# A change to a kernel

A Trainium2 kernel in raw Bass. Each change is traced through the code before it is run; then its result is given, and at the end why.

## The inputs

From the reference program:

~~~python
kernel_name = 'mk_seq_postln_d1_jaxref_r4_4b3da6'
~~~

The reference program's inputs, by name, type and shape:

~~~text
L0_attn_x: float32 [8, 512, 256]
L0_attn_Wq: float32 [256, 256]
L0_attn_bq: float32 [256]
L0_attn_Wk: float32 [256, 256]
L0_attn_bk: float32 [256]
L0_attn_Wv: float32 [256, 256]
L0_attn_bv: float32 [256]
L0_attn_Wg: float32 [256, 256]
L0_attn_bg: float32 [256]
L0_attn_Wo: float32 [256, 256]
L0_attn_bo: float32 [256]
L0_ffn_gate_w: float32 [16, 256]
L0_ffn_w1: float32 [16, 256, 128]
L0_ffn_w2: float32 [16, 128, 256]
L0_ffn_w3: float32 [16, 256, 128]
L0_ffn_ws1: float32 [256, 256]
L0_ffn_ws2: float32 [256, 256]
L0_ffn_ws3: float32 [256, 256]
~~~

## The kernel

This version passes the check below. Parts that the changes do not touch are left out, as marked.

~~~python
from contextlib import ExitStack
import concourse.bass as bass
from concourse import mybir
F32 = mybir.dt.float32
HI = mybir.dt.float16
LO = mybir.dt.bfloat16
U32 = mybir.dt.uint32
I32 = mybir.dt.int32
ALU = mybir.AluOpType
ACT = mybir.ActivationFunctionType
AX_X = mybir.AxisListType.X
P = 128
PLAN_STEPS = 12
LN_EPS = 1e-5
HDIM = 16
GROUPS = 4
TOP_GROUPS = 2
TOP_K = 4
TAKEN = -1.0
FILLER = -2.0
GATING_STEPS = 15
def attention_and_experts(nc: bass.Bass, x, Wq, bq, Wk, bk, Wv, bv, Wg, bg, Wo, bo,
                          gate_w, w1, w2, w3, ws1, ws2, ws3, plan_consts, out):
    NB, S, D = x.shape
    KC = D // P
    TT = S // P
    E, _, INTER = w1.shape
    SHARED = ws1.shape[1] // INTER
    NCH = SHARED + E
    PAIRS = NCH // 2
    WAVES = 2
    WB = NB // WAVES
    WT = WB * TT
    TILES = WT * TOP_K + E
    NPAIR = TILES // 2
    RING = 4
    GROUPS_OF_PAIRS = NPAIR // RING
    NS = SHARED * NB
    FILL_ROWS = 512
    FILLS = TILES * P // FILL_ROWS
    FILLS_PER_BATCH = 8
    assert (P, KC, TT, E, INTER, SHARED) == (128, 2, 4, 16, 128, 2) and NPAIR == RING * GROUPS_OF_PAIRS
    assert NB == 8 and WAVES == 2 and PAIRS == 9 and S == 512 and GROUPS_OF_PAIRS == 2 * WB + 2
    assert WAVES * FILLS == 5 * FILLS_PER_BATCH and TILES * P == FILLS * FILL_ROWS
    W13 = 2 * KC * INTER
    WCOLS = W13 + D
    EG = E // GROUPS
    xs_dram = [nc.dram_tensor(f"expert_in{w}", (TILES * P, D), F32, kind="Internal").ap() for w in range(WAVES)]
    ys_dram = [nc.dram_tensor(f"expert_out{w}", (TILES * P, D), F32, kind="Internal").ap() for w in range(WAVES)]
    with ExitStack() as ctx:
        def sb(name, shape, dt=F32):
            return ctx.enter_context(nc.sbuf_tensor(name, shape, dt))
        def bank(name):
            return ctx.enter_context(nc.psum_tensor(name, [P, 512], F32))
        def sem(name):
            return ctx.enter_context(nc.semaphore(name))
# ... lines 57 to 64 left out
        we_hi = sb("we_hi", [P, NCH, WCOLS], HI)
        we_lo = sb("we_lo", [P, NCH, WCOLS], LO)
# ... lines 67 to 107 left out
        marked = sb("marked", [P, TT, E + 8 - TOP_K])
        sel_all = sb("sel_all", [P, NB, TT, E], HI)
        c_all = sb("c_all", [P, NB, TT, E])
        plan_sb = sb("plan_sb", [P, P + E * E + WT + TILES])
        before_f = plan_sb[:, 0:P]
        earlier_e = plan_sb[:, P:P + E * E].rearrange("p (e f) -> p e f", e=E)
        starts = plan_sb[:, P + E * E:P + E * E + WT]
        tile_no = plan_sb[:, P + E * E + WT:]
        before = sb("before", [P, P], HI)
        ones = sb("ones", [P, P], HI)
        prefix = sb("prefix", [P, (WT + 1) * E])
        work = stage[:, :, :].rearrange("p s n -> p (s n)")
        n_tiles = sb("n_tiles", [P, E])
        first_tile = sb("first_tile", [P, E])
        tiles_end = sb("tiles_end", [P, E])
        first_slot = sb("first_slot", [P, E])
        slot_of = sb("slot_of", [P, WT, E])
        slot8 = sb("slot8", [P, WT, 8])
        slots = [sb(f"slots{w}", [P, WT, TOP_K], U32) for w in range(WAVES)]
        c_of_slot = [sb(f"c_of_slot{w}", [P, WT, TOP_K]) for w in range(WAVES)]
        tile_expert_f = sb("tile_expert_f", [1, TILES])
        tile_chunk = sb("tile_chunk", [1, WAVES * TILES, 1], I32)
        a_hi = [sb(f"a_hi{i}", [P, S], HI) for i in range(2)]
        a_lo = [sb(f"a_lo{i}", [P, S], LO) for i in range(2)]
        xsT_hi = [sb(f"xsT_hi{i}", [P, KC, 2 * P], HI) for i in range(2)]
        xsT_lo = [sb(f"xsT_lo{i}", [P, KC, 2 * P], LO) for i in range(2)]
        aT_hi = [sb(f"aT_hi{i}", [P, 2 * P], HI) for i in range(2)]
        aT_lo = [sb(f"aT_lo{i}", [P, 2 * P], LO) for i in range(2)]
# ... lines 136 to 146 left out
        h_banks = [[bank("h1_even"), bank("h3_even")], [bank("h1_odd"), bank("h3_odd")]]
        kv_bank = h_banks[0]
        qg_bank = h_banks[1]
        y_bank = [bank("y0"), bank("y1")]
# ... lines 151 to 176 left out
        c_ready, counted, plan_copied, plan_step = sem("c_ready"), sem("counted"), sem("plan_copied"), sem("plan_step")
        count_consts_ready, slots_ready = sem("count_consts_ready"), sem("slots_ready")
        experts_ready, c_of_slot_ready, weight_step = sem("experts_ready"), sem("c_of_slot_ready"), sem("weight_step")
# ... lines 180 to 182 left out
        ys_ready, ys_copied, combined = sem("ys_ready"), sem("ys_copied"), sem("combined")
# ... lines 184 to 187 left out
        def stage_sources(m):
            if isinstance(m, int) and m == 0:
                return [(ws1[:, s * INTER:(s + 1) * INTER], ws3[:, s * INTER:(s + 1) * INTER],
                         ws2[s * INTER:(s + 1) * INTER, :]) for s in range(SHARED)]
            return [(w1[2 * m - 2 + s], w3[2 * m - 2 + s], w2[2 * m - 2 + s]) for s in range(2)]
        def late(i, n):
            return not isinstance(i, int) or i >= n
        block = ctx.enter_context(nc.Block())
        @block.sync
        def _(sp):
            def load_x(b):
                sp.dma_start(x_in[:, :, :], x[b].rearrange("(t p) d -> p t d", p=P)).then_inc(x_loaded, 16)
            def load_stage(m):
                for s, (a1, a3, a2) in enumerate(stage_sources(m)):
                    for k, src in enumerate((a1, a3)):
                        dst = stage[:, s, 0:W13].rearrange("p (c k i) -> p c k i", c=KC, k=2)[:, :, k, :]
                        sp.dma_start(dst,
                                     src.rearrange("(c p) i -> p c i", p=P)).then_inc(stage_loaded, 16)
                    sp.dma_start(stage[:, s, W13:], a2).then_inc(stage_loaded, 16)
            load_x(0)
            for k, w in enumerate((Wk, Wv, Wq, Wg)):
                sp.dma_start(wa_stage[:, :, k * D:(k + 1) * D],
                             w.rearrange("(c p) n -> p c n", p=P)).then_inc(wa_loaded, 16)
            sp.dma_start(b_kv[:, 0:D], bk.partition_broadcast(P)).then_inc(small_loaded, 16)
            sp.dma_start(b_kv[:, D:], bv.partition_broadcast(P)).then_inc(small_loaded, 16)
            sp.dma_start(b_o[:, :], bo.partition_broadcast(P)).then_inc(small_loaded, 16)
            sp.dma_start(wo_sb[:, :, :], Wo.rearrange("(c p) n -> p c n", p=P)).then_inc(small_loaded, 16)
            sp.dma_start(gw_sb[:, :], gate_w).then_inc(small_loaded, 16)
            sp.dma_start(plan_sb[:, :], plan_consts).then_inc(small_loaded, 16)
            load_stage(0)
            xs_fill = [x_.rearrange("(n p r) d -> n p (r d)", p=P, r=FILL_ROWS // P) for x_ in xs_dram]
            xs_pairs = [x_.rearrange("(g t p) d -> g p t d", t=2, p=P) for x_ in xs_dram]
            ys_pairs = [y_.rearrange("(g t p) d -> g p t d", t=2, p=P) for y_ in ys_dram]
            def fill(i):
                w = i // FILLS
                sp.dma_start(xs_fill[w][i % FILLS], zeros).then_inc(zero_filled[w], 16)
            def next_x(b):
                sp.wait_ge(x_biased, b)
                load_x(b)
            def next_stage(m):
                sp.wait_ge(we_lo_ready, m)
                load_stage(m)
            next_x(1)
            sp.wait_ge(zeros_ready, 1)
            next_stage(1)
            next_x(2)
            for i in range(FILLS_PER_BATCH):
                fill(i)
            for b in range(1, 5):
                next_stage(2 * b)
                next_x(b + 2)
                for i in range(FILLS_PER_BATCH):
                    fill(FILLS_PER_BATCH * b + i)
                if 2 * b + 1 < PAIRS:
                    next_stage(2 * b + 1)
            next_x(NB - 1)
            def load_xs(w, p, r, first=False):
                if not first:
                    sp.wait_ge(xs_transposed, NPAIR * w + p - RING + 1)
                sp.dma_start(xs[r][:, :, :], xs_pairs[w][p]).then_inc(xs_loaded[r], 16)
            def store_ys(w, p, r):
                sp.wait_ge(ys_copied, NPAIR * w + p + 1)
                sp.dma_start(ys_pairs[w][p], ys[r][:, :, :]).then_inc(ys_stored[r], 16)
            def store_out(b):
                sp.wait_ge(out_ready, b + 1)
                sp.dma_start(out[b].rearrange("(t p) d -> p t d", p=P), o_sb[:, :, :]).then_inc(out_stored, 16)
            def group(w, q):
                for r in range(RING):
                    load_xs(w, RING * (q + 1) + r, r)
                    store_ys(w, RING * q + r, r)
            last = GROUPS_OF_PAIRS - 1
            for b in range(WB):
                sp.wait_ge(dispatched[b], 16 * TT * TOP_K)
            sp.wait_ge(kv_summed, NB)
            for r in range(RING):
                load_xs(0, r, r, first=True)
            with sp.Fori(0, last) as q:
                group(0, q)
            for b in range(WB, NB):
                sp.wait_ge(dispatched[b], 16 * TT * TOP_K)
            for r in range(RING):
                load_xs(1, r, r)
# ... lines 270 to 274 left out
                group(1, 2 * b + 2)
                group(1, 2 * b + 3)
            store_out(WB - 2)
            group(1, last - 1)
            for r in range(RING):
                store_ys(1, RING * last + r, r)
            with sp.Fori(WB - 1, NB) as b:
                store_out(b)
            sp.wait_ge(out_stored, 16 * NB)
        @block.gpsimd
        def _(pool):
# ... lines 286 to 306 left out
            pool.wait_ge(small_loaded, 16 * 8)
            def rstd_of(ln):
                pool.wait_ge(mv_ready, ln + 1)
                pool.tensor_tensor(var_eps[:, :], mv[:, :, 1], eps[:, :], ALU.add).then_inc(var_eps_ready, 1)
                pool.wait_ge(var_eps_ready, ln + 1)
                pool.tensor_tensor(rstd[:, :], var_eps[:, :], minus_half[:, :], ALU.pow).then_inc(rstd_ready, 1)
            def split_lo(m):
                pool.wait_ge(we_hi_ready, m + 1)
                for s in range(2):
                    c = 2 * m + s
                    last = pool.tensor_tensor(we_lo[:, c, :], stage[:, s, :], we_hi[:, c, :], ALU.subtract)
                last.then_inc(we_lo_ready, 1)
# ... lines 319 to 330 left out
            def dispatch(rows):
                for k, j in rows:
                    b, w = k // TT, k // WT
                    if k % WT == 0 and j == 0:
                        pool.wait_ge(slots_ready, w + 1)
                        pool.wait_ge(x1_kept, WB * (w + 1))
                        pool.wait_ge(zero_filled[w], 16 * FILLS)
                    pool.indirect_dma_start(xs_dram[w], bass.IndirectOffsetOnAxis(ap=slots[w][:, k % WT, j:j + 1], axis=0),
                                            x_all[:, b, k % TT, :], None).then_inc(dispatched[b], 16)
            def gather(k):
                w, i = k // WT, k % RING
                if k >= RING:
                    pool.wait_ge(combined, TOP_K * (k - RING + 1))
                for j in range(TOP_K):
                    pool.indirect_dma_start(y_got[i][:, j, :], None, ys_dram[w],
                                            bass.IndirectOffsetOnAxis(ap=slots[w][:, k % WT, j:j + 1], axis=0)
                                            ).then_inc(y_gathered[i], 16)
# ... lines 348 to 359 left out
            for w in range(WAVES):
                for r in range(RING):
                    pool.wait_ge(ys_stored[r], 16 * GROUPS_OF_PAIRS * (w + 1))
                for b in range(WB * w, WB * (w + 1)):
                    gather(TT * b)
                    gather(TT * b + 1)
                    if b > 0:
                        rstd_of(NB + b - 1)
                    gather(TT * b + 2)
                    gather(TT * b + 3)
            rstd_of(2 * NB - 1)
        @block.scalar
        def _(act):
            act.dma_start(b_q[:, :], bq.rearrange("(c p) -> p c", p=P), allow_slow_non_contiguous=True).then_inc(small_loaded, 16)
            act.dma_start(b_g[:, :], bg.rearrange("(c p) -> p c", p=P), allow_slow_non_contiguous=True).then_inc(small_loaded, 16)
            def xt_hi(b):
                for c in range(KC):
                    act.wait_ge(x_transposed, KC * b + c + 1)
                    act.activation(xT_hi[:, c, b, :], t_bank[c][:, :], ACT.Copy).then_inc(xt_hi_ready, 1)
            def x1t_hi(b):
                for c in range(KC):
                    act.wait_ge(x1_transposed, KC * b + c + 1)
                    act.activation(xT_hi[:, c, b, :], t_bank[c][:, :], ACT.Copy).then_inc(x1t_hi_ready, 1)
            def keep_x1(b):
                act.wait_ge(x1_ready, b + 1)
                act.activation(x_all[:, b, :, :], x1_sb[:, :, :], ACT.Copy).then_inc(x1_kept, 1)
            def split_hi(m):
                act.wait_ge(stage_loaded, 16 * 6 * (m + 1))
                act.activation(we_hi[:, 2 * m, :], stage[:, 0, :], ACT.Copy)
                act.activation(we_hi[:, 2 * m + 1, :], stage[:, 1, :], ACT.Copy).then_inc(we_hi_ready, 1)
            def routing_exp(b):
                act.wait_ge(gating_step, GATING_STEPS * b + 2)
                act.activation(r_exp[:, :, :], r_sub[:, :, :], ACT.Exp).then_inc(r_exp_ready, 1)
            def batch(b, prev, prev2, nxt, pairs=()):
                if prev2:
                    routing_exp(b - 2)
# ... lines 396 to 400 left out
                def q_relu(c):
                    act.wait_ge(q_projected, KC * b + c + 1)
                    if prev:
                        act.wait_ge(attended, KC * b)
                    act.activation(q_fm[:, c, :], qg_bank[c][:, :], ACT.Relu, bias=b_q[:, c:c + 1]).then_inc(q_relu_ready, 1)
                def q_expo(c):
                    act.wait_ge(q_min_ready, KC * b + c + 1)
                    act.wait_ge(q_relu_ready, KC * b + c + 1)
                    act.activation(q_min[:, c, :], q_min[:, c, :], ACT.Exp).then_inc(q_exp_ready, 1)
# ... lines 410 to 460 left out
            def xst_hi(g, r):
                act.wait_ge(xs_transposed, g + 1)
                if late(g, 2):
                    act.wait_ge(h_ready, g - 1)
                act.activation(xsT_hi[r % 2][:, :, :], t_bank[r % 2][:, :].rearrange("p (c n) -> p c n", c=KC),
                               ACT.Copy).then_inc(xst_hi_ready, 1)
            def ys_copy(g, r, group):
                act.wait_ge(ys_ready, g + 1)
                if late(group, 1):
                    act.wait_ge(ys_stored[r], 16 * group)
                act.activation(ys[r][:, :, :], y_bank[r % 2][:, :].rearrange("p (t d) -> p t d", t=2),
                               ACT.Copy).then_inc(ys_copied, 1)
# ... lines 473 to 483 left out
            def group(q, last=False):
                for r in range(RING):
                    pair(RING * q + r, r, not (last and r == RING - 1))
                    if r > 0:
                        ys_copy(RING * q + r - 1, r - 1, q)
                    elif late(q, 1):
                        ys_copy(RING * q - 1, RING - 1, q - 1)
# ... lines 491 to 503 left out
        def _(dve):
            def xt_lo(b):
                for c in range(KC):
                    dve.wait_ge(xt_hi_ready, KC * b + c + 1)
                    dve.tensor_tensor(xT_lo[:, c, b, :], t_bank[c][:, :], xT_hi[:, c, b, :],
                                      ALU.subtract).then_inc(xt_lo_ready, 1)
            def x1t_lo(b):
                for c in range(KC):
                    dve.wait_ge(x1t_hi_ready, KC * b + c + 1)
                    dve.tensor_tensor(xT_lo[:, c, b, :], t_bank[c][:, :], xT_hi[:, c, b, :],
                                      ALU.subtract).then_inc(x1t_lo_ready, 1)
            def kv_bias(b, t, prev):
                dve.wait_ge(kv_projected, TT * b + t + 1)
                if prev:
                    dve.wait_ge(kv_summed, b)
                dve.tensor_tensor(kv[:, t, :], kv_bank[t % 2][:, :], b_kv[:, :], ALU.add).then_inc(kv_biased, 1)
            def apply_gate(b, has_prev):
                for c in range(KC):
                    dve.wait_ge(attended, KC * b + c + 1)
                    dve.wait_ge(gate_ready, KC * b + c + 1)
                    if has_prev:
                        dve.wait_ge(wo_projected, 2 * b)
                    dve.tensor_tensor(gated[:, c, :], y_bank[c][:, :], gate[:, c, :], ALU.mult).then_inc(gated_ready, 1)
            def norm_stats(rows, ln):
                for t in range(TT):
                    last = dve.bn_stats(bn[:, t, :], rows(t))
                last.then_inc(bn_ready, 1)
                dve.wait_ge(bn_ready, ln + 1)
                dve.memset(wait_pad[:, :], 0.0)
                for t in range(TT):
                    last = dve.bn_aggr(mv[:, t, :], bn[:, t, :])
                last.then_inc(mv_ready, 1)
            def x1_rows(t):
                return x1_sb[:, t, :]
            def x_plus_bias(b):
                dve.wait_ge(x_transposed, KC * (b + 1))
                dve.tensor_tensor(x_all[:, b, :, :], x_in[:, :, :],
                                  b_o[:, :].unsqueeze(1).to_broadcast([P, TT, D]), ALU.add).then_inc(x_biased, 1)
            def normalize(rows, outs, ln, done):
                dve.wait_ge(rstd_ready, ln + 1)
                for t in range(TT):
                    last = dve.tensor_scalar(outs(t), rows(t), mv[:, t, 0:1], rstd[:, t:t + 1],
                                             ALU.subtract, ALU.mult)
                last.then_inc(done, 1)
# ... lines 548 to 559 left out
            def routing_head(b):
                at = GATING_STEPS * b
                logits = t_bank[1][:, 0:TT * E].rearrange("p (t e) -> p t e", t=TT)
                per_tile = [P, TT, E]
                dve.wait_ge(logits_ready, b + 1)
                dve.tensor_reduce(r_max[:, :], logits, AX_X, ALU.max).then_inc(gating_step, 1)
                dve.wait_ge(gating_step, at + 1)
                dve.tensor_tensor(r_sub[:, :, :], logits, r_max[:, :].unsqueeze(2).to_broadcast(per_tile),
                                  ALU.subtract).then_inc(gating_step, 1)
            def routing_tail(b):
# ... lines 570 to 593 left out
                dve.wait_ge(gating_step, at + 10)
                dve.tensor_scalar(g_sel[:, :, :], g_rank[:, :, :], float(TOP_GROUPS), None, ALU.is_lt).then_inc(gating_step, 1)
                dve.wait_ge(gating_step, at + 11)
                dve.tensor_tensor(masked[:, :, 0:E].rearrange("p t (g e) -> p t g e", g=GROUPS), grouped,
                                  g_sel[:, :, :].unsqueeze(3).to_broadcast([P, TT, GROUPS, EG]),
                                  ALU.mult).then_inc(gating_step, 1)
                dve.wait_ge(gating_step, at + 12)
                dve.memset(wait_pad[:, :], 0.0)
# ... lines 602 to 604 left out
                dve.wait_ge(gating_step, at + 13)
                dve.memset(top8[:, :, TOP_K:], FILLER).then_inc(gating_step, 1)
                dve.wait_ge(gating_step, at + 14)
                dve.memset(wait_pad[:, :], 0.0)
# ... lines 609 to 613 left out
                dve.scalar_tensor_tensor(c_all[:, b, :, :], marked[:, :, 0:E], TAKEN, score[:, :, :],
                                         ALU.is_equal, ALU.mult).then_inc(c_ready, 1)
            def plan_copy(w):
                dve.wait_ge(counted, w + 1)
                dve.tensor_copy(prefix[:, :], t_bank[0][:, 0:(WT + 1) * E]).then_inc(plan_copied, 1)
            def plan_slots(w):
                at = PLAN_STEPS * w
                by_tile = [P, WT, E]
                total = prefix[:, WT * E:]
                over = work[:, 0:E * WT].rearrange("p (e j) -> p e j", e=E)
                ahead = work[:, 0:E * E].rearrange("p (e f) -> p e f", e=E)
                dve.wait_ge(plan_copied, w + 1)
                dve.wait_ge(we_lo_ready, PAIRS)
                dve.tensor_tensor(over, total.unsqueeze(2).to_broadcast([P, E, WT]),
                                  starts.unsqueeze(1).to_broadcast([P, E, WT]), ALU.is_gt).then_inc(plan_step, 1)
                dve.wait_ge(plan_step, at + 1)
                dve.tensor_reduce(n_tiles[:, :], over, AX_X, ALU.add).then_inc(plan_step, 1)
                dve.wait_ge(plan_step, at + 2)
                dve.tensor_tensor(ahead, n_tiles[:, :].unsqueeze(1).to_broadcast([P, E, E]), earlier_e,
                                  ALU.mult).then_inc(plan_step, 1)
                dve.wait_ge(plan_step, at + 3)
                dve.tensor_reduce(first_tile[:, :], ahead, AX_X, ALU.add).then_inc(plan_step, 1)
                dve.wait_ge(plan_step, at + 4)
                dve.tensor_scalar(first_slot[:, :], first_tile[:, :], float(P), 1.0, ALU.mult, ALU.add).then_inc(plan_step, 1)
                dve.wait_ge(plan_step, at + 5)
                dve.tensor_tensor(slot_of[:, :, :], prefix[:, 0:WT * E].rearrange("p (t e) -> p t e", t=WT),
                                  first_slot[:, :].unsqueeze(1).to_broadcast(by_tile), ALU.add).then_inc(plan_step, 1)
                dve.wait_ge(plan_step, at + 6)
                dve.tensor_tensor(slot_of[:, :, :], slot_of[:, :, :],
                                  sel_all[:, WB * w:WB * (w + 1), :, :].rearrange("p b t e -> p (b t) e"),
                                  ALU.mult).then_inc(plan_step, 1)
                dve.wait_ge(plan_step, at + 7)
                for t in range(WT):
                    last = dve.max(slot8[:, t, :], slot_of[:, t, :])
                last.then_inc(plan_step, 1)
                dve.wait_ge(plan_step, at + 8)
                dve.tensor_scalar(slots[w][:, :, :], slot8[:, :, 0:TOP_K], 1.0, None, ALU.subtract).then_inc(slots_ready, 1)
            def plan_experts(w):
                at = PLAN_STEPS * w
                ended = work[0:1, 0:TILES * E].rearrange("p (t e) -> p t e", t=TILES)
                dve.tensor_tensor(tiles_end[:, :], first_tile[:, :], n_tiles[:, :], ALU.add).then_inc(plan_step, 1)
                dve.wait_ge(plan_step, at + 9)
                dve.tensor_tensor(ended, tile_no[0:1, :].unsqueeze(2).to_broadcast([1, TILES, E]),
                                  tiles_end[0:1, :].unsqueeze(1).to_broadcast([1, TILES, E]), ALU.is_ge).then_inc(plan_step, 1)
                dve.wait_ge(plan_step, at + 10)
                dve.tensor_reduce(tile_expert_f[:, :], ended, AX_X, ALU.add).then_inc(plan_step, 1)
                dve.wait_ge(plan_step, at + 11)
                dve.tensor_scalar(tile_expert_f[:, :], tile_expert_f[:, :], float(E - 1), float(SHARED),
                                  ALU.min, ALU.add).then_inc(plan_step, 1)
                dve.wait_ge(plan_step, at + 12)
                dve.tensor_copy(tile_chunk[:, TILES * w:TILES * (w + 1), 0], tile_expert_f[:, :]).then_inc(experts_ready, 1)
            def plan_weights(w):
                at = PLAN_STEPS * w
                for h in range(2):
                    rows = slice(WT // 2 * h, WT // 2 * (h + 1))
                    tiles = c_all[:, WB * w + WB // 2 * h:WB * w + WB // 2 * (h + 1), :, :].rearrange("p b t e -> p (b t) e")
                    by_slot = [P, WT // 2, TOP_K, E]
                    match = work[:, 0:WT // 2 * TOP_K * E].rearrange("p (t k e) -> p t k e", t=WT // 2, k=TOP_K)
                    if h == 1:
                        dve.wait_ge(c_of_slot_ready, 2 * w + 1)
                    else:
                        dve.wait_ge(experts_ready, w + 1)
                    dve.tensor_tensor(match, slot_of[:, rows, :].unsqueeze(2).to_broadcast(by_slot),
                                      slot8[:, rows, 0:TOP_K].unsqueeze(3).to_broadcast(by_slot),
                                      ALU.is_equal).then_inc(weight_step, 1)
                    dve.wait_ge(weight_step, 4 * w + 2 * h + 1)
                    dve.tensor_tensor(match, match, tiles.unsqueeze(2).to_broadcast(by_slot), ALU.mult).then_inc(weight_step, 1)
                    dve.wait_ge(weight_step, 4 * w + 2 * h + 2)
                    dve.tensor_reduce(c_of_slot[w][:, rows, :], match, AX_X, ALU.add).then_inc(c_of_slot_ready, 1)
            def batch(b, prev, prev2, nxt, plan=None):
                if prev:
# ... lines 685 to 704 left out
                def q_minimum(c):
                    dve.wait_ge(q_relu_ready, KC * b + c + 1)
                    if prev:
                        dve.wait_ge(q_ready, KC * b)
                    dve.tensor_scalar(q_min[:, c, :], qg_bank[c][:, :], b_q[:, c:c + 1], 0.0,
                                      ALU.add, ALU.min).then_inc(q_min_ready, 1)
# ... lines 711 to 751 left out
            def shared_hidden(g, par):
                dve.wait_ge(silu_ready, g + 1)
                dve.wait_ge(h3_ready, g + 1)
                if late(g, 1):
                    dve.wait_ge(a_lo_ready, g)
                dve.tensor_tensor(a_act[:, :], h_banks[par][1][:, :], s_act[:, :], ALU.mult).then_inc(a_ready, 1)
                dve.wait_ge(a_hi_ready, g + 1)
                dve.tensor_tensor(a_lo[par][:, :], a_act[:, :], a_hi[par][:, :], ALU.subtract).then_inc(a_lo_ready, 1)
# ... lines 760 to 790 left out
            def xst_lo(g, r):
                dve.wait_ge(xst_hi_ready, g + 1)
                dve.tensor_tensor(xsT_lo[r % 2][:, :, :], t_bank[r % 2][:, :].rearrange("p (c n) -> p c n", c=KC),
                                  xsT_hi[r % 2][:, :, :], ALU.subtract).then_inc(xst_lo_ready, 1)
            def pair(g, r, ahead=True):
                if ahead:
                    xst_lo(g + 1, r + 1)
                dve.wait_ge(pair_silu_ready, g + 1)
                if late(g, 1):
                    dve.wait_ge(at_lo_ready, g)
                dve.tensor_tensor(a_pair[:, :], h_banks[r % 2][0][:, 2 * P:], s_pair[:, :], ALU.mult).then_inc(pair_a_ready, 1)
                dve.wait_ge(at_hi_ready, g + 1)
                dve.tensor_tensor(aT_lo[r % 2][:, :], a_pair[:, :], aT_hi[r % 2][:, :], ALU.subtract).then_inc(at_lo_ready, 1)
            def combine(w, b, t):
                for j in range(TOP_K):
                    if j == 0:
                        dve.wait_ge(y_gathered[t], 16 * TOP_K * (b + 1))
                    if late(b, 1) or t > 0 or j > 0:
                        dve.wait_ge(combined, TOP_K * (TT * b + t) + j)
                    weight = c_of_slot[w][:, TT * (b - WB * w) + t, j:j + 1]
                    dve.scalar_tensor_tensor(x_all[:, b, t, :], y_got[t][:, j, :], weight, x_all[:, b, t, :],
                                             ALU.mult, ALU.add).then_inc(combined, 1)
            def final_stats(b):
                dve.wait_ge(combined, TOP_K * TT * (b + 1))
                dve.memset(wait_pad[:, :], 0.0)
                norm_stats(lambda t: x_all[:, b, t, :], NB + b)
            def final_norm(b):
                if late(b, 1):
                    dve.wait_ge(out_stored, 16 * b)
                normalize(lambda t: x_all[:, b, t, :], lambda t: o_sb[:, t, :], NB + b, out_ready)
            def group(q, adds=(), norm=None, stats=None, last=False):
                for r in range(RING):
                    pair(RING * q + r, r, not (last and r == RING - 1))
                    if adds and r % 2 == 1:
                        combine(0, *adds[r // 2])
                if norm is not None:
                    final_norm(norm)
                if stats is not None:
                    final_stats(stats)
# ... lines 830 to 838 left out
            with dve.Fori(1, WB) as b:
                group(q1 + 1 + 2 * b, [(b, 0), (b, 1)], norm=b - 1)
                group(q1 + 2 + 2 * b, [(b, 2), (b, 3)], stats=b)
            group(WAVES * q1 - 1, norm=WB - 1, last=True)
            plan_weights(1)
            dve.wait_ge(c_of_slot_ready, 4)
            tiles = [(b, t) for b in range(WB, NB) for t in range(TT)]
# ... lines 846 to 868 left out
        def _(pe):
            def product(dst, sta_hi, sta_lo, mov_hi, mov_lo, start, stop):
                pe.matmul(dst, sta_hi, mov_hi, start=start, stop=False)
                pe.matmul(dst, sta_hi, mov_lo, start=False, stop=False)
                return pe.matmul(dst, sta_lo, mov_hi, start=False, stop=stop)
            def transpose_x(src, done):
                for c in range(KC):
                    for t in range(TT):
                        last = pe.transpose(t_bank[c][:, t * P:(t + 1) * P], src[:, t, c * P:(c + 1) * P],
                                            ident[:, :])
                    last.then_inc(done, 1)
# ... lines 880 to 889 left out
            def project_features(b, m, col, done):
                cols = slice(col + m * P, col + (m + 1) * P)
                for c in range(KC):
                    last = product(qg_bank[m][:, :], wa_hi[:, c, cols], wa_lo[:, c, cols],
                                   xT_hi[:, c, b, :], xT_lo[:, c, b, :], c == 0, c == KC - 1)
                last.then_inc(done, 1)
            def project_out(b):
                for h in range(2):
                    pe.wait_ge(gated_ready, KC * (b + 1))
                    for t in range(2 * h, 2 * h + 2):
                        for c in range(KC):
                            last = pe.matmul(y_bank[h][:, (t % 2) * D:(t % 2 + 1) * D],
                                             gated[:, c, t * P:(t + 1) * P], wo_sb[:, c, :],
                                             start=c == 0, stop=c == KC - 1)
                    last.then_inc(wo_projected, 1)
            def sum_kv(b):
                pe.wait_ge(k_ready, b + 1)
                for c in range(KC):
                    for t in range(TT):
                        last = pe.matmul(kv_bank[0][:, c * P:(c + 1) * P], kv[:, t, c * P:(c + 1) * P],
                                         kv[:, t, D + c * P:D + (c + 1) * P], start=t == 0, stop=t == TT - 1)
                last.then_inc(kv_summed, 1)
            def attend(b):
                pe.wait_ge(kv_heads_ready, b + 1)
                pe.wait_ge(q_ready, KC * (b + 1))
                for c in range(KC):
                    pe.matmul(y_bank[c][:, :], kv_heads[:, c, :], q_fm[:, c, :], start=True,
                              stop=True).then_inc(attended, 1)
# ... lines 918 to 995 left out
            def up(g, n, par):
                if late(g, 2):
                    pe.wait_ge(a_ready, g - 1)
                for k, done in enumerate((h1_ready, h3_ready)):
                    for c in range(KC):
                        cols = slice((c * 2 + k) * INTER, (c * 2 + k + 1) * INTER)
                        last = product(h_banks[par][k][:, :], we_hi[:, par, cols], we_lo[:, par, cols],
                                       xT_hi[:, c, n, :], xT_lo[:, c, n, :], c == 0, c == KC - 1)
                    last.then_inc(done, 1)
# ... lines 1005 to 1038 left out
            def transpose_xs(g, r, use):
                pe.wait_ge(xs_loaded[r], 16 * use)
                if late(g, 2):
                    pe.wait_ge(xst_lo_ready, g - 1)
                for c in range(KC):
                    for i in range(2):
                        last = pe.transpose(t_bank[r % 2][:, c * 2 * P + i * P:c * 2 * P + (i + 1) * P],
                                            xs[r][:, i, c * P:(c + 1) * P], ident[:, :])
                last.then_inc(xs_transposed, 1)
            def chunks_of(g):
                return [pe.value_load(tile_chunk[0:1, 2 * g + i, :], min_val=SHARED, max_val=NCH - 1) for i in range(2)]
            def up_pair(g, r, chunks):
                pe.wait_ge(xst_lo_ready, g + 1)
                if late(g, 2):
                    pe.wait_ge(pair_a_ready, g - 1)
                for i in range(2):
                    tok = slice(i * P, (i + 1) * P)
                    for k in range(2):
                        for c in range(KC):
                            cols = slice((c * 2 + k) * INTER, (c * 2 + k + 1) * INTER)
                            last = product(h_banks[r % 2][0][:, k * 2 * P + i * P:k * 2 * P + (i + 1) * P],
                                           we_hi[:, chunks[i], cols], we_lo[:, chunks[i], cols],
                                           xsT_hi[r % 2][:, c, tok], xsT_lo[r % 2][:, c, tok], c == 0, c == KC - 1)
                last.then_inc(h_ready, 1)
            def down_pair(g, r, chunks):
                pe.wait_ge(at_lo_ready, g + 1)
                if late(g, 2):
                    pe.wait_ge(ys_copied, g - 1)
                for i in range(2):
                    tok = slice(i * P, (i + 1) * P)
                    last = product(y_bank[r % 2][:, i * D:(i + 1) * D], aT_hi[r % 2][:, tok], aT_lo[r % 2][:, tok],
                                   we_hi[:, chunks[i], W13:], we_lo[:, chunks[i], W13:], True, True)
                last.then_inc(ys_ready, 1)
            def group(q, last=False):
                for r in range(RING):
                    g = RING * q + r
                    if r > 0:
                        before_this = chunks
                    elif late(q, 1):
                        before_this = chunks_of(g - 1)
                    chunks = chunks_of(g)
                    if not (last and r == RING - 1):
                        transpose_xs(g + 1, (r + 1) % RING, q + 1 + (r + 1) // RING)
                    up_pair(g, r, chunks)
                    if r > 0 or late(q, 1):
                        down_pair(g - 1, (r - 1) % RING, before_this)
                return chunks
            all_groups = WAVES * GROUPS_OF_PAIRS
            pe.wait_ge(experts_ready, 1)
            pe.wait_ge(plan_copied, WAVES)
            pe.wait_ge(gating_step, GATING_STEPS * (NB - 1) + 2)
            transpose_xs(0, 0, 1)
            pe.wait_ge(a_ready, SHARED * WB)
            pe.wait_ge(shared_added, WB)
            group(0)
            with pe.Fori(1, GROUPS_OF_PAIRS) as q:
                group(q)
            pe.wait_ge(experts_ready, 2)
            with pe.Fori(GROUPS_OF_PAIRS, all_groups - 1) as q:
                group(q)
            chunks = group(all_groups - 1, last=True)
            pe.wait_ge(pair_a_ready, RING * all_groups - 1)
            up(SHARED * WB, WB, 0)
            down_pair(RING * all_groups - 1, RING - 1, chunks)
            pe.wait_ge(pair_a_ready, RING * all_groups)
            up(SHARED * WB + 1, WB, 1)
            pe.wait_ge(ys_copied, RING * all_groups)
            with pe.Fori(WB + 1, NB) as n:
                up(SHARED * n, n, 0)
# ... lines 1108 to 1110 left out
_INS = ["L0_attn_x", "L0_attn_Wq", "L0_attn_bq", "L0_attn_Wk", "L0_attn_bk", "L0_attn_Wv", "L0_attn_bv",
        "L0_attn_Wg", "L0_attn_bg", "L0_attn_Wo", "L0_attn_bo", "L0_ffn_gate_w", "L0_ffn_w1", "L0_ffn_w2",
        "L0_ffn_w3", "L0_ffn_ws1", "L0_ffn_ws2", "L0_ffn_ws3"]
def _plan_constants(np, token_tiles, experts):
    tiles = token_tiles * TOP_K + experts
    before = np.triu(np.ones((P, P)), 1)
    earlier_e = np.tril(np.ones((experts, experts)), -1).reshape(1, -1)
    starts = P * np.arange(token_tiles).reshape(1, -1)
    tile_no = np.arange(tiles).reshape(1, -1)
    rows = [np.broadcast_to(a, (P, a.shape[1])) for a in (before, earlier_e, starts, tile_no)]
    return np.concatenate(rows, axis=1).astype(np.float32)
def kernel(**inputs):
    import numpy as _np
    import concourse.bacc as _bacc
    from concourse.bass_utils import run_bass_kernel_spmd as _run
    nc = _bacc.Bacc("TRN2", target_bir_lowering=False, num_devices=1)
    arrays, args = {}, []
    tokens_sent = inputs["L0_attn_x"].shape[0] * inputs["L0_attn_x"].shape[1] // 2
    experts = inputs["L0_ffn_gate_w"].shape[0]
    sources = dict(inputs, plan_consts=_plan_constants(_np, tokens_sent // P, experts))
    for name in _INS + ["plan_consts"]:
        a = _np.ascontiguousarray(sources[name])
        arrays[f"in_{name}"] = a
        args.append(nc.dram_tensor(f"in_{name}", a.shape, mybir.dt.from_np(a.dtype), kind="ExternalInput").ap())
    shape = arrays["in_L0_attn_x"].shape
    args.append(nc.dram_tensor("out_0", shape, F32, kind="ExternalOutput").ap())
    attention_and_experts(nc, *args)
    r = _run(nc, [arrays], core_ids=[0])
    return r.results[0]["out_0"]
~~~

## The check

Each version is built for the chip and then run in the instruction-level simulator with its race detector on. The run must end, and the outputs must be finite and agree with the reference within bounds. A version can fail by a data race, a semaphore race, a deadlock, NaN or inf, wrong values, a read of memory that it has not written, or a refusal by the build. The simulator fills memory that was never written with NaN and refuses most reads of bytes that still belong to an earlier tile.

## Change 1, to the kernel above

~~~diff
--- before.py
+++ after.py
@@ -31,22 +31,23 @@
     WAVES = 2
     WB = NB // WAVES
     WT = WB * TT
-    TILES = WT * TOP_K + E
-    NPAIR = TILES // 2
+    NPAIR = WT * TOP_K // 2 + E
+    PAIR = 2 * P
+    SLOTS = NPAIR * PAIR
+    MOST = WT // 2
     RING = 4
     GROUPS_OF_PAIRS = NPAIR // RING
-    NS = SHARED * NB
     FILL_ROWS = 512
-    FILLS = TILES * P // FILL_ROWS
-    FILLS_PER_BATCH = 8
+    FILLS = SLOTS // FILL_ROWS
+    FILLS_PER_BATCH = 12
     assert (P, KC, TT, E, INTER, SHARED) == (128, 2, 4, 16, 128, 2) and NPAIR == RING * GROUPS_OF_PAIRS
-    assert NB == 8 and WAVES == 2 and PAIRS == 9 and S == 512 and GROUPS_OF_PAIRS == 2 * WB + 2
-    assert WAVES * FILLS == 5 * FILLS_PER_BATCH and TILES * P == FILLS * FILL_ROWS
+    assert NB == 8 and WAVES == 2 and PAIRS == 9 and S == 512 and GROUPS_OF_PAIRS >= 2 * WB + 2
+    assert WAVES * FILLS == 4 * FILLS_PER_BATCH and SLOTS == FILLS * FILL_ROWS
     W13 = 2 * KC * INTER
     WCOLS = W13 + D
     EG = E // GROUPS
-    xs_dram = [nc.dram_tensor(f"expert_in{w}", (TILES * P, D), F32, kind="Internal").ap() for w in range(WAVES)]
-    ys_dram = [nc.dram_tensor(f"expert_out{w}", (TILES * P, D), F32, kind="Internal").ap() for w in range(WAVES)]
+    xs_dram = [nc.dram_tensor(f"expert_in{w}", (SLOTS, D), F32, kind="Internal").ap() for w in range(WAVES)]
+    ys_dram = [nc.dram_tensor(f"expert_out{w}", (SLOTS, D), F32, kind="Internal").ap() for w in range(WAVES)]
     with ExitStack() as ctx:
         def sb(name, shape, dt=F32):
             return ctx.enter_context(nc.sbuf_tensor(name, shape, dt))
@@ -108,25 +109,25 @@
         marked = sb("marked", [P, TT, E + 8 - TOP_K])
         sel_all = sb("sel_all", [P, NB, TT, E], HI)
         c_all = sb("c_all", [P, NB, TT, E])
-        plan_sb = sb("plan_sb", [P, P + E * E + WT + TILES])
+        plan_sb = sb("plan_sb", [P, P + E * E + MOST + NPAIR])
         before_f = plan_sb[:, 0:P]
         earlier_e = plan_sb[:, P:P + E * E].rearrange("p (e f) -> p e f", e=E)
-        starts = plan_sb[:, P + E * E:P + E * E + WT]
-        tile_no = plan_sb[:, P + E * E + WT:]
+        starts = plan_sb[:, P + E * E:P + E * E + MOST]
+        pair_no = plan_sb[:, P + E * E + MOST:]
         before = sb("before", [P, P], HI)
         ones = sb("ones", [P, P], HI)
         prefix = sb("prefix", [P, (WT + 1) * E])
         work = stage[:, :, :].rearrange("p s n -> p (s n)")
-        n_tiles = sb("n_tiles", [P, E])
-        first_tile = sb("first_tile", [P, E])
-        tiles_end = sb("tiles_end", [P, E])
+        n_pairs = sb("n_pairs", [P, E])
+        first_pair = sb("first_pair", [P, E])
+        pairs_end = sb("pairs_end", [P, E])
         first_slot = sb("first_slot", [P, E])
         slot_of = sb("slot_of", [P, WT, E])
         slot8 = sb("slot8", [P, WT, 8])
         slots = [sb(f"slots{w}", [P, WT, TOP_K], U32) for w in range(WAVES)]
         c_of_slot = [sb(f"c_of_slot{w}", [P, WT, TOP_K]) for w in range(WAVES)]
-        tile_expert_f = sb("tile_expert_f", [1, TILES])
-        tile_chunk = sb("tile_chunk", [1, WAVES * TILES, 1], I32)
+        pair_expert_f = sb("pair_expert_f", [1, NPAIR])
+        pair_chunk = sb("pair_chunk", [1, WAVES * NPAIR, 1], I32)
         a_hi = [sb(f"a_hi{i}", [P, S], HI) for i in range(2)]
         a_lo = [sb(f"a_lo{i}", [P, S], LO) for i in range(2)]
         xsT_hi = [sb(f"xsT_hi{i}", [P, KC, 2 * P], HI) for i in range(2)]
@@ -231,13 +232,11 @@
             sp.wait_ge(zeros_ready, 1)
             next_stage(1)
             next_x(2)
-            for i in range(FILLS_PER_BATCH):
-                fill(i)
             for b in range(1, 5):
                 next_stage(2 * b)
                 next_x(b + 2)
                 for i in range(FILLS_PER_BATCH):
-                    fill(FILLS_PER_BATCH * b + i)
+                    fill(FILLS_PER_BATCH * (b - 1) + i)
                 if 2 * b + 1 < PAIRS:
                     next_stage(2 * b + 1)
             next_x(NB - 1)
@@ -275,7 +274,8 @@
                 group(1, 2 * b + 2)
                 group(1, 2 * b + 3)
             store_out(WB - 2)
-            group(1, last - 1)
+            with sp.Fori(2 * WB, last) as q:
+                group(1, q)
             for r in range(RING):
                 store_ys(1, RING * last + r, r)
             with sp.Fori(WB - 1, NB) as b:
@@ -363,11 +363,11 @@
                 for b in range(WB * w, WB * (w + 1)):
                     gather(TT * b)
                     gather(TT * b + 1)
-                    if b > 0:
+                    if b > WB * w:
                         rstd_of(NB + b - 1)
                     gather(TT * b + 2)
                     gather(TT * b + 3)
-            rstd_of(2 * NB - 1)
+                rstd_of(NB + WB * (w + 1) - 1)
         @block.scalar
         def _(act):
             act.dma_start(b_q[:, :], bq.rearrange("(c p) -> p c", p=P), allow_slow_non_contiguous=True).then_inc(small_loaded, 16)
@@ -620,21 +620,21 @@
                 at = PLAN_STEPS * w
                 by_tile = [P, WT, E]
                 total = prefix[:, WT * E:]
-                over = work[:, 0:E * WT].rearrange("p (e j) -> p e j", e=E)
+                over = work[:, 0:E * MOST].rearrange("p (e j) -> p e j", e=E)
                 ahead = work[:, 0:E * E].rearrange("p (e f) -> p e f", e=E)
                 dve.wait_ge(plan_copied, w + 1)
                 dve.wait_ge(we_lo_ready, PAIRS)
-                dve.tensor_tensor(over, total.unsqueeze(2).to_broadcast([P, E, WT]),
-                                  starts.unsqueeze(1).to_broadcast([P, E, WT]), ALU.is_gt).then_inc(plan_step, 1)
+                dve.tensor_tensor(over, total.unsqueeze(2).to_broadcast([P, E, MOST]),
+                                  starts.unsqueeze(1).to_broadcast([P, E, MOST]), ALU.is_gt).then_inc(plan_step, 1)
                 dve.wait_ge(plan_step, at + 1)
-                dve.tensor_reduce(n_tiles[:, :], over, AX_X, ALU.add).then_inc(plan_step, 1)
+                dve.tensor_reduce(n_pairs[:, :], over, AX_X, ALU.add).then_inc(plan_step, 1)
                 dve.wait_ge(plan_step, at + 2)
-                dve.tensor_tensor(ahead, n_tiles[:, :].unsqueeze(1).to_broadcast([P, E, E]), earlier_e,
+                dve.tensor_tensor(ahead, n_pairs[:, :].unsqueeze(1).to_broadcast([P, E, E]), earlier_e,
                                   ALU.mult).then_inc(plan_step, 1)
                 dve.wait_ge(plan_step, at + 3)
-                dve.tensor_reduce(first_tile[:, :], ahead, AX_X, ALU.add).then_inc(plan_step, 1)
+                dve.tensor_reduce(first_pair[:, :], ahead, AX_X, ALU.add).then_inc(plan_step, 1)
                 dve.wait_ge(plan_step, at + 4)
-                dve.tensor_scalar(first_slot[:, :], first_tile[:, :], float(P), 1.0, ALU.mult, ALU.add).then_inc(plan_step, 1)
+                dve.tensor_scalar(first_slot[:, :], first_pair[:, :], float(PAIR), 1.0, ALU.mult, ALU.add).then_inc(plan_step, 1)
                 dve.wait_ge(plan_step, at + 5)
                 dve.tensor_tensor(slot_of[:, :, :], prefix[:, 0:WT * E].rearrange("p (t e) -> p t e", t=WT),
                                   first_slot[:, :].unsqueeze(1).to_broadcast(by_tile), ALU.add).then_inc(plan_step, 1)
@@ -650,18 +650,18 @@
                 dve.tensor_scalar(slots[w][:, :, :], slot8[:, :, 0:TOP_K], 1.0, None, ALU.subtract).then_inc(slots_ready, 1)
             def plan_experts(w):
                 at = PLAN_STEPS * w
-                ended = work[0:1, 0:TILES * E].rearrange("p (t e) -> p t e", t=TILES)
-                dve.tensor_tensor(tiles_end[:, :], first_tile[:, :], n_tiles[:, :], ALU.add).then_inc(plan_step, 1)
+                ended = work[0:1, 0:NPAIR * E].rearrange("p (g e) -> p g e", g=NPAIR)
+                dve.tensor_tensor(pairs_end[:, :], first_pair[:, :], n_pairs[:, :], ALU.add).then_inc(plan_step, 1)
                 dve.wait_ge(plan_step, at + 9)
-                dve.tensor_tensor(ended, tile_no[0:1, :].unsqueeze(2).to_broadcast([1, TILES, E]),
-                                  tiles_end[0:1, :].unsqueeze(1).to_broadcast([1, TILES, E]), ALU.is_ge).then_inc(plan_step, 1)
+                dve.tensor_tensor(ended, pair_no[0:1, :].unsqueeze(2).to_broadcast([1, NPAIR, E]),
+                                  pairs_end[0:1, :].unsqueeze(1).to_broadcast([1, NPAIR, E]), ALU.is_ge).then_inc(plan_step, 1)
                 dve.wait_ge(plan_step, at + 10)
-                dve.tensor_reduce(tile_expert_f[:, :], ended, AX_X, ALU.add).then_inc(plan_step, 1)
+                dve.tensor_reduce(pair_expert_f[:, :], ended, AX_X, ALU.add).then_inc(plan_step, 1)
                 dve.wait_ge(plan_step, at + 11)
-                dve.tensor_scalar(tile_expert_f[:, :], tile_expert_f[:, :], float(E - 1), float(SHARED),
+                dve.tensor_scalar(pair_expert_f[:, :], pair_expert_f[:, :], float(E - 1), float(SHARED),
                                   ALU.min, ALU.add).then_inc(plan_step, 1)
                 dve.wait_ge(plan_step, at + 12)
-                dve.tensor_copy(tile_chunk[:, TILES * w:TILES * (w + 1), 0], tile_expert_f[:, :]).then_inc(experts_ready, 1)
+                dve.tensor_copy(pair_chunk[:, NPAIR * w:NPAIR * (w + 1), 0], pair_expert_f[:, :]).then_inc(experts_ready, 1)
             def plan_weights(w):
                 at = PLAN_STEPS * w
                 for h in range(2):
@@ -839,7 +839,10 @@
             with dve.Fori(1, WB) as b:
                 group(q1 + 1 + 2 * b, [(b, 0), (b, 1)], norm=b - 1)
                 group(q1 + 2 + 2 * b, [(b, 2), (b, 3)], stats=b)
-            group(WAVES * q1 - 1, norm=WB - 1, last=True)
+            group(q1 + 1 + 2 * WB, norm=WB - 1)
+            with dve.Fori(q1 + 2 + 2 * WB, WAVES * q1 - 1) as q:
+                group(q)
+            group(WAVES * q1 - 1, last=True)
             plan_weights(1)
             dve.wait_ge(c_of_slot_ready, 4)
             tiles = [(b, t) for b in range(WB, NB) for t in range(TT)]
@@ -1045,44 +1048,46 @@
                         last = pe.transpose(t_bank[r % 2][:, c * 2 * P + i * P:c * 2 * P + (i + 1) * P],
                                             xs[r][:, i, c * P:(c + 1) * P], ident[:, :])
                 last.then_inc(xs_transposed, 1)
-            def chunks_of(g):
-                return [pe.value_load(tile_chunk[0:1, 2 * g + i, :], min_val=SHARED, max_val=NCH - 1) for i in range(2)]
-            def up_pair(g, r, chunks):
+            def chunk_of(g):
+                return pe.value_load(pair_chunk[0:1, g, :], min_val=SHARED, max_val=NCH - 1)
+            def up_pair(g, r, chunk):
                 pe.wait_ge(xst_lo_ready, g + 1)
                 if late(g, 2):
                     pe.wait_ge(pair_a_ready, g - 1)
-                for i in range(2):
-                    tok = slice(i * P, (i + 1) * P)
-                    for k in range(2):
-                        for c in range(KC):
-                            cols = slice((c * 2 + k) * INTER, (c * 2 + k + 1) * INTER)
-                            last = product(h_banks[r % 2][0][:, k * 2 * P + i * P:k * 2 * P + (i + 1) * P],
-                                           we_hi[:, chunks[i], cols], we_lo[:, chunks[i], cols],
-                                           xsT_hi[r % 2][:, c, tok], xsT_lo[r % 2][:, c, tok], c == 0, c == KC - 1)
+                for k in range(2):
+                    for c in range(KC):
+                        cols = slice((c * 2 + k) * INTER, (c * 2 + k + 1) * INTER)
+                        last = product(h_banks[r % 2][0][:, k * PAIR:(k + 1) * PAIR],
+                                       we_hi[:, chunk, cols], we_lo[:, chunk, cols],
+                                       xsT_hi[r % 2][:, c, :], xsT_lo[r % 2][:, c, :], c == 0, c == KC - 1)
                 last.then_inc(h_ready, 1)
-            def down_pair(g, r, chunks):
+            def down_pair(g, r, chunk):
                 pe.wait_ge(at_lo_ready, g + 1)
                 if late(g, 2):
                     pe.wait_ge(ys_copied, g - 1)
-                for i in range(2):
-                    tok = slice(i * P, (i + 1) * P)
-                    last = product(y_bank[r % 2][:, i * D:(i + 1) * D], aT_hi[r % 2][:, tok], aT_lo[r % 2][:, tok],
-                                   we_hi[:, chunks[i], W13:], we_lo[:, chunks[i], W13:], True, True)
-                last.then_inc(ys_ready, 1)
+                w2_hi, w2_lo = we_hi[:, chunk, W13:], we_lo[:, chunk, W13:]
+                dst, tok = y_bank[r % 2][:, 0:D], slice(0, P)
+                pe.matmul(dst, aT_hi[r % 2][:, tok], w2_hi, start=True, stop=False)
+                pe.matmul(dst, aT_lo[r % 2][:, tok], w2_hi, start=False, stop=False)
+                pe.matmul(dst, aT_hi[r % 2][:, tok], w2_lo, start=False, stop=True)
+                dst, tok = y_bank[r % 2][:, D:], slice(P, PAIR)
+                pe.matmul(dst, aT_hi[r % 2][:, tok], w2_lo, start=True, stop=False)
+                pe.matmul(dst, aT_hi[r % 2][:, tok], w2_hi, start=False, stop=False)
+                pe.matmul(dst, aT_lo[r % 2][:, tok], w2_hi, start=False, stop=True).then_inc(ys_ready, 1)
             def group(q, last=False):
                 for r in range(RING):
                     g = RING * q + r
                     if r > 0:
-                        before_this = chunks
+                        before_this = chunk
                     elif late(q, 1):
-                        before_this = chunks_of(g - 1)
-                    chunks = chunks_of(g)
+                        before_this = chunk_of(g - 1)
+                    chunk = chunk_of(g)
                     if not (last and r == RING - 1):
                         transpose_xs(g + 1, (r + 1) % RING, q + 1 + (r + 1) // RING)
-                    up_pair(g, r, chunks)
+                    up_pair(g, r, chunk)
                     if r > 0 or late(q, 1):
                         down_pair(g - 1, (r - 1) % RING, before_this)
-                return chunks
+                return chunk
             all_groups = WAVES * GROUPS_OF_PAIRS
             pe.wait_ge(experts_ready, 1)
             pe.wait_ge(plan_copied, WAVES)
@@ -1096,10 +1101,10 @@
             pe.wait_ge(experts_ready, 2)
             with pe.Fori(GROUPS_OF_PAIRS, all_groups - 1) as q:
                 group(q)
-            chunks = group(all_groups - 1, last=True)
+            chunk = group(all_groups - 1, last=True)
             pe.wait_ge(pair_a_ready, RING * all_groups - 1)
             up(SHARED * WB, WB, 0)
-            down_pair(RING * all_groups - 1, RING - 1, chunks)
+            down_pair(RING * all_groups - 1, RING - 1, chunk)
             pe.wait_ge(pair_a_ready, RING * all_groups)
             up(SHARED * WB + 1, WB, 1)
             pe.wait_ge(ys_copied, RING * all_groups)
@@ -1112,12 +1117,12 @@
         "L0_attn_Wg", "L0_attn_bg", "L0_attn_Wo", "L0_attn_bo", "L0_ffn_gate_w", "L0_ffn_w1", "L0_ffn_w2",
         "L0_ffn_w3", "L0_ffn_ws1", "L0_ffn_ws2", "L0_ffn_ws3"]
 def _plan_constants(np, token_tiles, experts):
-    tiles = token_tiles * TOP_K + experts
+    pairs = token_tiles * TOP_K // 2 + experts
     before = np.triu(np.ones((P, P)), 1)
     earlier_e = np.tril(np.ones((experts, experts)), -1).reshape(1, -1)
-    starts = P * np.arange(token_tiles).reshape(1, -1)
-    tile_no = np.arange(tiles).reshape(1, -1)
-    rows = [np.broadcast_to(a, (P, a.shape[1])) for a in (before, earlier_e, starts, tile_no)]
+    starts = 2 * P * np.arange(token_tiles // 2).reshape(1, -1)
+    pair_no = np.arange(pairs).reshape(1, -1)
+    rows = [np.broadcast_to(a, (P, a.shape[1])) for a in (before, earlier_e, starts, pair_no)]
     return np.concatenate(rows, axis=1).astype(np.float32)
 def kernel(**inputs):
     import numpy as _np
~~~

### Trace

1. The hunks, in order.
 - Constants: `TILES` goes; `PAIR`, `SLOTS`, `MOST` come; `NS` goes; `NPAIR`, `FILLS` and `FILLS_PER_BATCH` change; the shapes of `xs_dram` and `ys_dram` change.
 - SBUF: `plan_sb` columns, `pair_no`, `n_pairs`, `first_pair`, `pairs_end`, `pair_expert_f`, `pair_chunk`.
 - SP fills: the first eight are removed, then twelve per batch (`zero_filled`).
 - SP wave 1: `group(1, last - 1)` becomes a loop over `Fori(2 * WB, last)`.
 - Pool: `rstd_of` order changes around the wave boundary (`mv_ready`, `rstd_ready`).
 - DVE plan: `over`, `ahead`, `first_slot`, `ended` use 256-row pairs.
 - DVE groups: `norm=WB - 1` moves before the last group, and a loop is added.
 - PE: one chunk per pair, 256-wide `up_pair` (`h_banks`), new term order in `down_pair` (`y_bank`).
 - Host: `_plan_constants`.

2. Constants. WT = 16, so NPAIR = 32 + 16 = 48, SLOTS = 48·256 = 12288, MOST = 8, GROUPS_OF_PAIRS = 12, FILLS = 24. The asserts hold: 48 = 4·12, 48·256 = 24·512, 12 ≥ 10. Is 48 enough? A wave has 2048 tokens with four choices, 8192 rows. The sum of ceil(n_e/256) over 16 experts is below 32 + 16. One expert takes a token at most once, so it has at most 2048 rows, which is 8 pairs = MOST.

3. Plan constants. `plan_sb` has 128 + 256 + 8 + 48 = 440 columns (480 before). The host concatenates 128, 256, `np.arange(token_tiles // 2)` = 8, and `np.arange(pairs)` = 48, where `tokens_sent // P` = 16. The DMA shapes match. `starts` = 0, 256, …, 1792. SBUF use shrinks, so space is no question.

4. Plan arithmetic. `over` counts starts below the total: total 256 gives one pair, 257 gives two, 0 gives none. `first_slot = first_pair * 256 + 1`, and the later `subtract 1.0` yields the slot. The largest value is 12288, exact in fp32. `work` has 2·768 = 1536 columns; `ended` takes 768, `over` 128, `ahead` 256. `ended` for pair g counts experts with g ≥ pairs_end. An empty expert has its predecessor's end and is skipped correctly. Surplus pairs give 16, clipped to 15 and shifted by 2 to 17 = NCH − 1. Step semaphores still number 12: eight in `plan_slots` and four in `plan_experts`. Every renamed tile is written before it is read, with the same `plan_step` waits.

5. Fills. For b = 1 the indices are 0..11, b = 2 gives 12..23, b = 3 gives 24..35, b = 4 gives 36..47. With `w = i // FILLS`, wave 0 gets 24 and wave 1 gets 24. Pool waits `zero_filled[w]` at 16·24 = 384, which is the full total, so no partial completion can satisfy it. Can removal of the early eight close a cycle? The last wave-0 fill sat in b = 2 before (20 fills: 8, 8, then 4) and sits in b = 2 now, behind `next_stage(4)` and `next_x(4)` as before. The last wave-1 fill stays in b = 4. The waits ahead of each wave's last fill are identical. `zeros` is still guarded by `zeros_ready`; its declaration is left out.

6. SP loops. Wave 0: `Fori(0, 11)` loads groups 1..11 and stores 0..10. The final stores of wave 0 are in left-out lines or in the boundary code. For wave 1, the left-out lines start the loop whose printed tail runs `group(1, 2b+2)` and `group(1, 2b+3)`. In the passing code it was followed by `group(1, 8)`, so it ends at 7. Now 8, 9, 10 follow, loading groups 9, 10, 11, and then row group 11 is stored. The load wait is `NPAIR * w + p - RING + 1`; for w = 1, p = 44 it is 48 + 41 = 89, reached when pair 88 (r = 0, the same ring slot) is transposed. The index is sound.

7. DVE groups. Taking q1 as GROUPS_OF_PAIRS = 12 (its line is left out, and the old last group `WAVES * q1 - 1` agrees with q1 = 10), the b loop ends at q1 + 8 = 20. Then come 21, a one-trip loop for 22, and 23 with `last`. No gap and no repeat. In group 22, `xst_lo(g + 1, r + 1)` at r = 3 uses buffer 4 % 2 = 0, correct for pair 92.

8. Does the earlier `norm=WB - 1` deadlock? `final_norm(3)` needs `rstd_ready` ≥ NB + 4 = 12 and `out_stored` ≥ 48. Under the old Pool order `rstd_of(11)` came after the wave-1 `ys_stored` wait, which needs groups 21 to 23, a cycle with the new place. The Pool change moves it: w = 0 runs 8, 9, 10, then `rstd_of(NB + WB * (w + 1) - 1)` = 11 before the w = 1 wait. `rstd_of(11)` needs `mv_ready` ≥ 12, raised by `stats=b` with b = 3 in group 20. Of Pool, that group needs only work ahead of `rstd_of(11)`, such as the wave-0 gathers, already issued. The cycle does not exist.

9. `out_stored` ≥ 48 needs `store_out(2)`, which SP issues before `group(1, 8)`, after `out_ready` ≥ 3 from `norm=2` in DVE group 19 (local 7). SP had to load local group 7 for that and did. Then `store_out(3)` comes at the end, and a later `final_norm(4)` waits 64. `o_sb` keeps its guard.

10. Remaining Pool order: w = 1 runs b = 5, 6, 7 giving 12, 13, 14, then 15. All eight statistics 8..15 appear once, increasing. `rstd` overwrite for 12 waits on `mv_ready` 13, which follows norm 11 on DVE. Gathers 16..19 wait `combined` 52..64, all raised by wave 0's 64 additions. The y ring remains guarded.

11. PE `up_pair`. Stationary is `we_hi[:, chunk, cols]` (128 columns), moving `xsT_hi[:, c, :]` 256 wide, output 256 fp32 columns at 0 or 256 of one 2 KiB bank, within the bank limit. The second group's start clears the bank's bits, as the Trainium skill's PSUM page states, but k = 0 is finished and its data stays. The layout k·256 + token matches DVE's `h_banks[r % 2][0][:, 2 * P:]`.

12. `down_pair`. First half: hi·hi, lo·hi, hi·lo. Second half: hi·lo with start, then hi·hi, lo·hi. All three terms are present in each, and the halves follow one another, so no partial sum is cut. The fp16 with bf16 mixtures already occur in `product`. The final matmul raises `ys_ready` once; TensorE matmuls complete in program order per the skill's TensorE page, so both halves are done.

13. `pair_chunk` has 96 entries; g reaches 95. Wave 1 entries 48..95 are written before `experts_ready` 2, awaited before group 12. At q = 12, r = 0, `chunk_of(47)` reads wave 0's value. Carrying `chunk` across r and reloading at r = 0 is consistent; the last group returns chunk 95 to the trailing `down_pair`.

14. Counts elsewhere: Pool's `ys_stored` waits 16·12 = 192 and 384, against 12 stores per ring slot per wave. `transpose_xs` uses reach 24, equal to the loads per slot. Whether `NS` or an old name survives in left-out lines (ACT group loops, `shared_block`) cannot be seen; no printed line uses one.

15. Weighing: no printed fault was found. The riskiest access is DVE's earlier read of `rstd` in `final_norm(3)` at group 21, closed by Pool's `rstd_of(NB + WB * (w + 1) - 1)` ahead of the wave-1 waits. The forecast is a pass, with the left-out loop bounds as the residual doubt.

Verdict before the run: it passes the check (chance of passing: 88 in 100).

### Result

The version passed the check.

## Why change 1 passed

A near version deadlocked:

~~~text
DeadlockException: Deadlock detected!
simulate(): machine quiescent with 9 timeline(s) still parked — deadlock:
  Core 0: ACT waits for DVE, DVE waits for PL, PL waits for SP, SP waits for ACT.
  The program has branches, so an instruction said to be still to come may never run.
  Core 0: ACT is stuck at I-2135 (RegisterAlu, just before kernel.py:483): pair_a_ready (Sem185) is 88 and must be >= 89. DVE I-3756 (TensorTensor, kernel.py:801) would add 1, but comes 8 instructions after I-3743, where DVE is stuck; 7 more instructions would add to it.
[cut]
~~~

From that version to this one:

~~~diff
--- before.py
+++ after.py
@@ -364,9 +364,9 @@
                     gather(TT * b)
                     gather(TT * b + 1)
-                    if b > 0:
+                    if b > WB * w:
                         rstd_of(NB + b - 1)
                     gather(TT * b + 2)
                     gather(TT * b + 3)
-            rstd_of(2 * NB - 1)
+                rstd_of(NB + WB * (w + 1) - 1)
         @block.scalar
         def _(act):
~~~

The change moves DVE's `norm=WB - 1` from the last group to group 21, two groups before the end. `final_norm(3)` waits there for `rstd_ready` ≥ 12. Pool raises that only in `rstd_of(11)`, which is now called by `rstd_of(NB + WB * (w + 1) - 1)` at the end of wave 0, before Pool waits for wave 1's `ys_stored`. Its input, `mv_ready` ≥ 12, comes from the statistics of group 20.

The near version kept `if b > 0`, so `rstd_of(11)` stood behind `pool.wait_ge(ys_stored[r], 16 * GROUPS_OF_PAIRS * (w + 1))` with w = 1. The message gives the ring: ACT waits for DVE, DVE for Pool, Pool for SP, SP for ACT. `pair_a_ready` stopped at 88 = 22·4, so DVE had finished the pairs of groups 0 to 21 and stopped before pair 88. The message does not name the semaphore of I-3743, but it says that DVE waits for Pool, and `rstd_ready` is the only semaphore raised by Pool that DVE's code awaits between pair 87 and pair 88. Pool then waits for stores of groups 22 and 23, which need DVE.

The rule comes from the code: a wait placed inside the pair stream must not depend on that stream's end. The starting kernel had the old Pool order too, but its `norm=WB - 1` ran after the last group's pairs, so DVE owed wave 1's pair stream nothing more.

The trace in hindsight. The forecast was right. Step 8 decided it: it took the old Pool order together with the new norm place, found the cycle that the near version shows, and closed it with the moved `rstd_of`. Steps 6, 7, 10 and 14 rest partly on left-out lines: SP's wave boundary and loop head, the value of q1, DVE's tail, and surviving old names. The pass settles the doubt of step 14 about `NS` and other old names, and the unseen loop bounds, in the simulator; no chip run is shown.

To carry over. When a consumer's wait is moved earlier in one engine's stream, find the producer on the other engine and check that it does not sit behind a wait for work which the first engine has still to do after the new place.
